# Order of the row scatter, its completion wait and the two per-head row gathers in the GpSimd cycle

A Trainium2 kernel in raw Bass, reviewed for correctness before it was run.

## The reference

~~~python
import numpy as np
import jax
import jax.numpy as jnp
def _softmax(x, axis=-1):
    return jax.nn.softmax(x, axis=axis)
def _gelu(x):
    return jax.nn.gelu(x, approximate=True)
def _silu(x):
    return jax.nn.silu(x)
def _sigmoid(x):
    return jax.nn.sigmoid(x)
def _layernorm(x, axis=-1, eps=1e-05):
    m = jnp.mean(x, axis=axis, keepdims=True)
    v = jnp.var(x, axis=axis, keepdims=True)
    return (x - m) / jnp.sqrt(v + eps)
def _scatter_add(tgt, idx, src, axis=0):
    return tgt.at[idx].add(src)
def _segment_sum(src, seg, n):
    return jax.ops.segment_sum(src, seg, n)
kernel_name = 'mk_conv_preact_d2_conv_nchw1024_r4_456f6f'
def setup_inputs(seed: int=0):
    np.random.seed(seed)
    _w = jnp.asarray
    def _rec_inputs():
        import jax
        import jax.numpy as jnp
        _gk = jax.random.key(seed)
        x = -7.109e-05 + 0.9999 * jax.random.normal(jax.random.fold_in(_gk, 1), (16, 256, 32, 32), jnp.float32)
        return x
    x = _rec_inputs()
    def _L0_conv_setup():
        import jax, jax.numpy as jnp
        import numpy as np
        key = jax.random.key(seed)
        ks = jax.random.split(key, 7)
        B, C, H, W = (16, 256, 32, 32)
        E, R = (8, 16)
        return {'x': jax.random.normal(ks[0], (B, C, H, W), dtype=jnp.float32), 'W1': jax.random.normal(ks[1], (E, R, C), dtype=jnp.float32) * 0.03, 'b1': jax.random.normal(ks[2], (E, R), dtype=jnp.float32) * 0.01, 'W2': jax.random.normal(ks[3], (E, C, R), dtype=jnp.float32) * 0.03, 'b2': jax.random.normal(ks[4], (E, C), dtype=jnp.float32) * 0.01, 'Wg': jax.random.normal(ks[5], (E, C), dtype=jnp.float32) * 0.03, 'bg': jax.random.normal(ks[6], (E,), dtype=jnp.float32) * 0.01}
    _L0_conv_all = _L0_conv_setup()
    _L0_conv_in = {k: v for k, v in _L0_conv_all.items() if k in ('W1', 'b1', 'W2', 'b2', 'Wg', 'bg')}
    del _L0_conv_all
    def _L1_conv_setup():
        import jax, jax.numpy as jnp
        import numpy as np
        from jax import lax
        C1 = 256
        C2 = 256
        D_STATE = 8
        HEADS = 2
        D_INNER = 256
        D_HEAD = D_INNER // HEADS
        def _mobius_perm(mobius, H, W):
            ys, xs = jnp.meshgrid(jnp.linspace(-1.0, 1.0, H), jnp.linspace(-1.0, 1.0, W), indexing='ij')
            z = (xs + 1j * ys).reshape(-1).astype(jnp.complex64)
            perms = []
            for h in range(mobius.shape[0]):
                a, b, c, d = (mobius[h, 0], mobius[h, 1], mobius[h, 2], mobius[h, 3])
                s = jnp.sqrt(jnp.clip(jnp.abs(a * d - b * c), 0.001))
                a, b, c, d = (a / s, b / s, c / s, d / s)
                w = (a * z + b) / (c * z + d + 1e-06)
                score = jnp.real(w) + 1.3 * jnp.imag(w)
                perms.append(jnp.argsort(score))
            return jnp.stack(perms, 0)
        def _gather_last(v, idx):
            return jnp.take_along_axis(v, jnp.broadcast_to(idx, v.shape[:-1] + (idx.shape[-1],)), axis=-1)
        def _selective_scan(x, dt, A, Bt, Ct, D):
            Bsz, Hh, Dh, N = x.shape
            S = A.shape[-1]
            dA = jnp.exp(dt[:, :, None, :] * A[None, :, :, None])
            dB = dt[:, :, None, :] * Bt
            def step(h, inp):
                dA_t, dB_t, x_t, C_t = inp
                h = dA_t[:, :, None, :] * h + dB_t[:, :, None, :] * x_t[..., None]
                y_t = jnp.einsum('bhds,bhs->bhd', h, C_t)
                return (h, y_t)
            h0 = jnp.zeros((Bsz, Hh, Dh, S), x.dtype)
            inputs = (jnp.moveaxis(dA, -1, 0), jnp.moveaxis(dB, -1, 0), jnp.moveaxis(x, -1, 0), jnp.moveaxis(Ct, -1, 0))
            _, ys = lax.scan(step, h0, inputs)
            return jnp.moveaxis(ys, 0, -1) + D[None, :, None, None] * x
        key = jax.random.key(seed)
        ks = jax.random.split(key, 8)
        S = D_STATE
        x = jax.random.normal(ks[0], (8, C1, 32, 32), jnp.float32)
        in_proj_w = jax.random.normal(ks[1], (3 * D_INNER, C1), jnp.float32) / np.sqrt(C1)
        in_proj_b = jnp.zeros((3 * D_INNER,), jnp.float32)
        dw_w = jax.random.normal(ks[2], (D_INNER, 1, 3), jnp.float32) / np.sqrt(3.0)
        dw_b = jnp.zeros((D_INNER,), jnp.float32)
        dbc_w = jax.random.normal(ks[3], (HEADS * (1 + 2 * S), D_INNER), jnp.float32) / np.sqrt(D_INNER)
        dbc_b = jnp.zeros((HEADS * (1 + 2 * S),), jnp.float32)
        A_log = jnp.log(jnp.tile(jnp.arange(1, S + 1, dtype=jnp.float32), (HEADS, 1)))
        Dparam = jnp.ones((HEADS,), jnp.float32)
        mobius = jnp.tile(jnp.array([[1.0, 0.0, 0.0, 1.0]], jnp.float32), (HEADS, 1)) + 0.05 * jax.random.normal(ks[4], (HEADS, 4), jnp.float32)
        out_proj_w = jax.random.normal(ks[5], (C2, D_INNER), jnp.float32) / np.sqrt(D_INNER)
        out_proj_b = jnp.zeros((C2,), jnp.float32)
        return dict(x=x, in_proj_w=in_proj_w, in_proj_b=in_proj_b, dw_w=dw_w, dw_b=dw_b, dbc_w=dbc_w, dbc_b=dbc_b, A_log=A_log, Dparam=Dparam, mobius=mobius, out_proj_w=out_proj_w, out_proj_b=out_proj_b)
    _L1_conv_all = _L1_conv_setup()
    _L1_conv_in = {k: v for k, v in _L1_conv_all.items() if k in ('in_proj_w', 'in_proj_b', 'dw_w', 'dw_b', 'dbc_w', 'dbc_b', 'A_log', 'Dparam', 'mobius', 'out_proj_w', 'out_proj_b')}
    del _L1_conv_all
    return {'x': x, 'L0_conv_W1': _L0_conv_in['W1'], 'L0_conv_b1': _L0_conv_in['b1'], 'L0_conv_W2': _L0_conv_in['W2'], 'L0_conv_b2': _L0_conv_in['b2'], 'L0_conv_Wg': _L0_conv_in['Wg'], 'L0_conv_bg': _L0_conv_in['bg'], 'L1_conv_in_proj_w': _L1_conv_in['in_proj_w'], 'L1_conv_in_proj_b': _L1_conv_in['in_proj_b'], 'L1_conv_dw_w': _L1_conv_in['dw_w'], 'L1_conv_dw_b': _L1_conv_in['dw_b'], 'L1_conv_dbc_w': _L1_conv_in['dbc_w'], 'L1_conv_dbc_b': _L1_conv_in['dbc_b'], 'L1_conv_A_log': _L1_conv_in['A_log'], 'L1_conv_Dparam': _L1_conv_in['Dparam'], 'L1_conv_mobius': _L1_conv_in['mobius'], 'L1_conv_out_proj_w': _L1_conv_in['out_proj_w'], 'L1_conv_out_proj_b': _L1_conv_in['out_proj_b']}
def reference(x, L0_conv_W1, L0_conv_b1, L0_conv_W2, L0_conv_b2, L0_conv_Wg, L0_conv_bg, L1_conv_in_proj_w, L1_conv_in_proj_b, L1_conv_dw_w, L1_conv_dw_b, L1_conv_dbc_w, L1_conv_dbc_b, L1_conv_A_log, L1_conv_Dparam, L1_conv_mobius, L1_conv_out_proj_w, L1_conv_out_proj_b):
    import jax
    import jax.numpy as jnp
    def _L0_conv_ref(x, W1, b1, W2, b2, Wg, bg):
        import jax, jax.numpy as jnp
        import numpy as np
        y = jnp.mean(x, axis=(2, 3))
        gate = jax.nn.softmax(y @ Wg.T + bg, axis=1)
        h = jax.nn.relu(jnp.einsum('bc,erc->ber', y, W1) + b1)
        s = jnp.einsum('ber,ecr->bec', h, W2) + b2
        scale = jax.nn.sigmoid(jnp.einsum('bec,be->bc', s, gate))
        return x * scale[:, :, None, None]
    def _L1_conv_ref(x, in_proj_w, in_proj_b, dw_w, dw_b, dbc_w, dbc_b, A_log, Dparam, mobius, out_proj_w, out_proj_b):
        import jax, jax.numpy as jnp
        import numpy as np
        from jax import lax
        C1 = 256
        C2 = 256
        D_STATE = 8
        HEADS = 2
        D_INNER = 256
        D_HEAD = D_INNER // HEADS
        def _mobius_perm(mobius, H, W):
            ys, xs = jnp.meshgrid(jnp.linspace(-1.0, 1.0, H), jnp.linspace(-1.0, 1.0, W), indexing='ij')
            z = (xs + 1j * ys).reshape(-1).astype(jnp.complex64)
            perms = []
            for h in range(mobius.shape[0]):
                a, b, c, d = (mobius[h, 0], mobius[h, 1], mobius[h, 2], mobius[h, 3])
                s = jnp.sqrt(jnp.clip(jnp.abs(a * d - b * c), 0.001))
                a, b, c, d = (a / s, b / s, c / s, d / s)
                w = (a * z + b) / (c * z + d + 1e-06)
                score = jnp.real(w) + 1.3 * jnp.imag(w)
                perms.append(jnp.argsort(score))
            return jnp.stack(perms, 0)
        def _gather_last(v, idx):
            return jnp.take_along_axis(v, jnp.broadcast_to(idx, v.shape[:-1] + (idx.shape[-1],)), axis=-1)
        def _selective_scan(x, dt, A, Bt, Ct, D):
            Bsz, Hh, Dh, N = x.shape
            S = A.shape[-1]
            dA = jnp.exp(dt[:, :, None, :] * A[None, :, :, None])
            dB = dt[:, :, None, :] * Bt
            def step(h, inp):
                dA_t, dB_t, x_t, C_t = inp
                h = dA_t[:, :, None, :] * h + dB_t[:, :, None, :] * x_t[..., None]
                y_t = jnp.einsum('bhds,bhs->bhd', h, C_t)
                return (h, y_t)
            h0 = jnp.zeros((Bsz, Hh, Dh, S), x.dtype)
            inputs = (jnp.moveaxis(dA, -1, 0), jnp.moveaxis(dB, -1, 0), jnp.moveaxis(x, -1, 0), jnp.moveaxis(Ct, -1, 0))
            _, ys = lax.scan(step, h0, inputs)
            return jnp.moveaxis(ys, 0, -1) + D[None, :, None, None] * x
        Bsz, _, H, W = x.shape
        N = H * W
        heads, S = A_log.shape
        d_inner = dw_w.shape[0]
        d_head = d_inner // heads
        xz = jax.nn.silu(jnp.einsum('oc,bchw->bohw', in_proj_w, x) + in_proj_b[None, :, None, None])
        x_ssm, res, gate = jnp.split(xz, 3, axis=1)
        xf = x_ssm.reshape(Bsz, d_inner, N)
        xf = lax.conv_general_dilated(xf, dw_w, (1,), [(1, 1)], dimension_numbers=('NCH', 'OIH', 'NCH'), feature_group_count=d_inner) + dw_b[None, :, None]
        xf = jax.nn.silu(xf)
        x_h = xf.reshape(Bsz, heads, d_head, N)
        perm = _mobius_perm(mobius, H, W)
        x_h = _gather_last(x_h, perm[None, :, None, :])
        dbc = (jnp.einsum('oc,bcn->bon', dbc_w, xf) + dbc_b[None, :, None]).reshape(Bsz, heads, 1 + 2 * S, N)
        dt = jax.nn.softplus(dbc[:, :, 0])
        B_t = dbc[:, :, 1:1 + S]
        C_t = dbc[:, :, 1 + S:]
        dt = _gather_last(dt, perm[None, :, :])
        B_t = _gather_last(B_t, perm[None, :, None, :])
        C_t = _gather_last(C_t, perm[None, :, None, :])
        A = -jnp.exp(A_log)
        y_h = _selective_scan(x_h, dt, A, B_t, C_t, Dparam)
        inv = jnp.argsort(perm, axis=-1)
        y_h = _gather_last(y_h, inv[None, :, None, :])
        y = y_h.reshape(Bsz, d_inner, H, W)
        y = y * jax.nn.silu(gate) + res
        return jax.nn.silu(jnp.einsum('oc,bchw->bohw', out_proj_w, y) + out_proj_b[None, :, None, None])
    def _gn(v, G=32, eps=1e-05):
        B_, C_, H_, W_ = v.shape
        g = v.reshape(B_, G, C_ // G, H_, W_)
        m = jnp.mean(g, axis=(2, 3, 4), keepdims=True)
        s = jnp.var(g, axis=(2, 3, 4), keepdims=True)
        return ((g - m) / jnp.sqrt(s + eps)).reshape(v.shape)
    def _ln_c(v, eps=1e-06):
        m = jnp.mean(v, axis=1, keepdims=True)
        s = jnp.var(v, axis=1, keepdims=True)
        return (v - m) / jnp.sqrt(s + eps)
    def _ln_t(v, eps=1e-05):
        m = jnp.mean(v, axis=-1, keepdims=True)
        s = jnp.var(v, axis=-1, keepdims=True)
        return (v - m) / jnp.sqrt(s + eps)
    def _to_tokens(v):
        B_, C_, H_, W_ = v.shape
        return v.reshape(B_, C_, H_ * W_).transpose(0, 2, 1)
    def _from_tokens(t, like):
        B_, C_, H_, W_ = like.shape
        return t.transpose(0, 2, 1).reshape(B_, C_, H_, W_)
    x = x + _L0_conv_ref(_gn(x), L0_conv_W1, L0_conv_b1, L0_conv_W2, L0_conv_b2, L0_conv_Wg, L0_conv_bg)
    x = x + _L1_conv_ref(_gn(x), L1_conv_in_proj_w, L1_conv_in_proj_b, L1_conv_dw_w, L1_conv_dw_b, L1_conv_dbc_w, L1_conv_dbc_b, L1_conv_A_log, L1_conv_Dparam, L1_conv_mobius, L1_conv_out_proj_w, L1_conv_out_proj_b)
    return x
_drawn_inputs = setup_inputs
def setup_inputs(seed=0):
    import zlib
    import numpy as np
    out = dict(_drawn_inputs(seed))
    spreads = {'L1_conv_in_proj_b': (0.0, 0.311),
     'L1_conv_dw_b': (0.0, 0.8),
     'L1_conv_dbc_b': (0.0, 0.8),
     'L1_conv_Dparam': (1.0, 0.6),
     'L1_conv_out_proj_b': (0.0, 0.1)}
    factors = {'L0_conv_W1': 64.0,
     'L0_conv_b1': 64.0,
     'L0_conv_W2': 64.0,
     'L0_conv_b2': 64.0,
     'L0_conv_Wg': 64.0,
     'L0_conv_bg': 64.0,
     'L1_conv_A_log': 8.0,
     'L1_conv_mobius': 8.0}
    for name, (base, spread) in spreads.items():
        noise = np.random.default_rng([zlib.crc32(name.encode()), seed]).standard_normal(out[name].shape)
        drawn = base * np.exp(spread * noise) if base else spread * noise
        out[name] = jnp.asarray(drawn.astype(out[name].dtype))
    for name, factor in factors.items():
        out[name] = (out[name] * factor).astype(out[name].dtype)
    return out
~~~

## The kernel before

This version passed the check below.

Parts that the change does not touch are left out, as marked.

~~~python
import numpy as np
from contextlib import ExitStack
import concourse.bass as bass
from concourse import mybir
F32 = mybir.dt.float32
U32 = mybir.dt.uint32
ALU = mybir.AluOpType
ACT = mybir.ActivationFunctionType
AX = mybir.AxisListType
P = 128
B, C, IMG = 16, 256, 32
N = IMG * IMG
CT = C // P
H, S = 2, 8
E, R = 8, 16
NB = 2
PH = B // NB
NT = N // P
L = 16
CPT = P // L
NC = N // L
K1 = 1 + 2 * S
ROW = NB * (P + K1)
XROW = NB * (P + S + 1)
CROW = NB * (1 + S)
Q = NB * NT
HALF = 512
EPS = 1e-5
SEG, CUM = 0, Q * L
EEW = CUM + Q
ARG, BETWEEN, CTURN = EEW, EEW + 2 * Q, EEW + 3 * Q
D_CHUNK, D_UPTO, D_BLOCK, D_W = 0, NT, 2 * NT, 3 * NT
CONST_WIDTHS = dict(ident=P, after=P, upto=P, ones=P, fromstart=L, chunk=CPT, causal=P // 2, diag=L, gridcol=2 * NT,
                    block=P, behind=P, earlier=CPT, again=H * Q, own=NT, carry=P,
                    before=P, group=P)
SETUP_ONLY = ("before", "group")
CONST_AT = {}
# ... lines 38 to 41 left out
SETUP_W = sum(CONST_WIDTHS[_name] for _name in SETUP_ONLY)
CONST_W = _at - SETUP_W
PRM_P, PRM_S, PRM_B, PRM_BIAS, PRM_W = 0, 2, 4, 6, 12
GROUPS = ((0, 2 * NB), (2 * NB, B - 2 * NB))
# ... lines 46 to 65 left out
def build(nc, x_d, w1g_d, b1g_d, w2_d, b2_d, inw_d, inb_d, dww_d, dwb_d, dbcw_d, dbcb_d, alog_d,
          alogt_d, dpar_d, mob_d, outw_d, outb_d, const_d, out_d):
    with ExitStack() as ctx:
        def sb(name, width, dt=F32):
            return ctx.enter_context(nc.sbuf_tensor(name, [P, width], dt))
        def sem(name):
            return ctx.enter_context(nc.semaphore(name))
# ... lines 73 to 76 left out
        xt_d = nc.dram_tensor("xt_scratch", [H * N, ROW], F32)
        yt_d = nc.dram_tensor("yt_scratch", [H * N, NB * P], F32)
        cd_d = nc.dram_tensor("cd_scratch", [H * N, S * NB], F32)
        HK = H * K1
        XB = 3
# ... lines 82 to 112 left out
        W_OFF = S * EEW
        HQ = H * Q
        DO, DN, UPTO = (k * HQ for k in (10, 11, 12))
        U = CT * B
        W1G, B1G, W2, B2 = 0, 272, 408, 664
        BN, A_SUM, A_SQ, MEAN, SQ, T, SQR = 2048, 2432, 2448, 2464, 2496, 2528, 2560
        VAR, MG, TMP, SC, RSTD, A_, B_, HID = 2688, 2720, 2752, 2784, 2816, 2848, 2880, 2912
        GROUP_AT = 3200
        STAGED = (xb[0], xb[1], xb[2], gt, big, xp, gt, big)
        BY_ACT = 4
        TIES, LATER, BASE, RANK = 16, 32, 48, 64
        ROW_TILES = 4
        INB, DWW, DWB, OUTB, DBCB, ANEG, DPAR, MOB, ANEGT = 0, 6, 12, 14, 16, 50, 66, 68, 84
        pj = [ctx.enter_context(nc.psum_tensor(f"pj{i}", [P, HALF], F32)) for i in range(4)]
        tp = [ctx.enter_context(nc.psum_tensor(f"tp{i}", [P, HALF], F32)) for i in range(2)]
        sg = ctx.enter_context(nc.psum_tensor("sg", [P, HALF], F32))
        st = ctx.enter_context(nc.psum_tensor("st", [P, HALF], F32))
# ... lines 130 to 178 left out
        y_full, y_drained = sem("y_full"), sem("y_drained")
        stage_ready = sem("stage_ready")
        conv_step = [sem(f"conv_step{ct}") for ct in range(CT)]
        xf_ready = sem("xf_ready")
        sp_v = sem("sp_v")
        sp_a = sem("sp_a")
        r_ready = sem("r_ready")
        sg_full = sem("sg_full")
        ee_ready = sem("ee_ready")
        w_ready = sem("w_ready")
        bc_step = sem("bc_step")
        bblk_ready = sem("bblk_ready")
        cblk_ready = sem("cblk_ready")
        m_step = sem("m_step")
        mblk_ready = sem("mblk_ready")
        st_full = sem("st_full")
        scan_step = sem("scan_step")
        carry_ready = sem("carry_ready")
        carry_full = sem("carry_full")
        states_ready = sem("states_ready")
        g_ready = sem("g_ready")
        z_ready = sem("z_ready")
        out_ready = sem("out_ready")
        pool_passed = sem("pool_passed")
        A_U, R_U, G_U, E_U, O_U = NB * 4, H * NB * 2, NB * 4, NB * 4, NB * 4
        X_U, Y_U = NB * NT, NB * H * 2
        BIAS_TILES = NT // 2
        BIAS_U = 1 + NT // BIAS_TILES
        def wait(eng, semaphore, value):
            if isinstance(value, int) and value <= 0:
                return
            eng.wait_ge(semaphore, value)
        def first(i):
            return isinstance(i, int) and i == 0
        def last_phase(i):
            return isinstance(i, int) and i == PH - 1
        def ends_next(i):
            return isinstance(i, int) and i >= PH - 2
        def residual_at(i):
            return stage if last_phase(i) else rs
        def x_loads(i):
            return 16 * (1 + i // XB)
        def x_landed(i, b):
            return x_in[i][b] if i < XB else staged_in[i - XB][b]
        def staged(i, b, ct, off=0, n=N):
            return v(STAGED[i], (b * CT + ct) * N + off, (1, n))
        def comparison(h, j, off, n):
            if j < ROW_TILES:
                tensor, at = ((crow, 2 * N), (mblk, 0))[h]
                at += sum(N - k * P for k in range(j)) // 2
                off -= j * P
            else:
                tensor, at = (bblk, cblk)[h], (j - ROW_TILES) * (N - ROW_TILES * P) // 2
                off -= ROW_TILES * P
            return v(tensor, at + off // 2, (1, n // 2)).bitcast(mybir.dt.bfloat16)
        def x_view(par, b, ct, off=0, n=N):
            return v(xb[par], (b * CT + ct) * N + off, (1, n))
        x_dram = x_d.rearrange("b (t p) n -> p b t n", p=P)
        out_dram = out_d.rearrange("b (t p) n -> p b t n", p=P)
        block = ctx.enter_context(nc.Block())
        @block.sync
        def _(sp):
            def load_x(i, par, b):
                at = i * NB + b
                sp.dma_start(v(xb[par], b * CT * N, (CT * N, 1), (N, CT), (1, N)), x_dram[:, at:at + 1]).then_inc(x_in[par][b], 16)
            def load_for_statistics(i):
                for b in range(NB):
                    if i < XB:
                        load_x(i, i, b)
                    else:
                        at = i * NB + b
                        sp.dma_start(v(STAGED[i], b * CT * N, (N, CT), (1, N)), x_dram[:, at]).then_inc(staged_in[i - XB][b], 16)
            sp.dma_start(v(small, MOB, (1, 8)), bass.AP(mob_d.tensor, 0, [[0, P], [1, 8]])).then_inc(grid_in, 16)
            sp.dma_start(cst[:, :], const_d[:, P:CONST_W]).then_inc(grid_in, 16)
            sp.dma_start(v(dw, HK, (1, P)), const_d[:, 0:P]).then_inc(grid_in, 16)
            load_for_statistics(0)
            load_for_statistics(1)
            sp.dma_start(v(inw, 0, (3 * C, CT), (1, 3 * C)), inw_d).then_inc(proj_in, 16)
            for ct in range(CT):
                sp.dma_start(v(dw, (1 - ct) * (HK + P), (1, HK)), dbcw_d[:, ct]).then_inc(proj_in, 16)
            load_for_statistics(2)
            load_for_statistics(3)
            sp.dma_start(v(outw, 0, (C, CT), (1, C)), outw_d).then_inc(proj_in, 16)
            load_for_statistics(4)
            load_for_statistics(5)
            for i in (6, 7):
                sp.wait_ge(stats_done, i - 2)
                sp.wait_ge(stats_done_a, min(i - 2, BY_ACT) * NB)
                load_for_statistics(i)
            def store_c(i):
                sp.wait_ge(rows_scattered, 256 * (i + 1))
                sp.dma_start(bass.AP(cd_d, 0, [[S * NB, P], [P * S * NB, H * NT], [1, S * NB]]),
                             bass.AP(xt_d, NB * (P + 1 + S), [[ROW, P], [P * ROW, H * NT], [1, S * NB]])).then_inc(c_stored, 16)
            def load_rows(i):
                if first(i):
                    sp.wait_ge(stats_done, 6)
                else:
                    sp.wait_ge(r_full, 2 * H * i)
                sp.dma_start(v(cn, 0, (CROW, H * NT), (1, CROW)),
                             bass.AP(xt_d, NB * (P + S), [[ROW, P], [P * ROW, H * NT], [1, CROW]])).then_inc(dbc_rows_in, 16)
                def by_places(h, off, width):
                    return (v(xp, h * NT * XROW + off, (XROW, NT), (1, width)),
                            bass.AP(xt_d, h * N * ROW + off, [[NT * ROW, P], [ROW, NT], [1, width]]))
                for h in range(H):
                    sp.dma_start(*by_places(h, NB * P, NB * (S + 1))).then_inc(dbc_rows_in, 16)
                for h in range(H):
                    sp.dma_start(*by_places(h, 0, NB * P)).then_inc(x_rows_in[h], 16)
            def load_c(i):
                sp.wait_ge(c_stored, 16 * (i + 1))
                if not first(i):
                    sp.wait_ge(y_full, i * Y_U)
                run = NT * L * S * NB
                for h in range(H):
                    sp.dma_start(v(crow, h * run, (1, run)), bass.AP(cd_d, h * CPT * run, [[run, CPT], [0, L], [1, run]])).then_inc(crow_in[h], 16)
            def store_y(i, h):
                sp.wait_ge(r_drained, i * R_U + (h + 1) * 4)
                for b, p0, parts, to in ((0, 0, P, 0), (1, 0, P // 2, P // 2), (1, P // 2, P // 2, 0)):
                    sp.dma_start(bass.AP(yt_d, (h * N + to * NT) * NB * P + b * P, [[NT * NB * P, parts], [NB * P, NT], [1, P]]),
                                 v(rs, h * NT * NB * P + b * P, (NB * P, NT), (1, P), parts=parts, p0=p0)).then_inc(y_stored[h], 16)
            def store_out(i, b):
                sp.wait_ge(out_ready, (i * NB + b + 1) * CT)
                at = i * NB + b
                sp.dma_start(out_dram[:, at:at + 1], v(xb[i % XB], b * CT * N, (CT * N, 1), (N, CT), (1, N))).then_inc(out_stored[i % XB][b], 16)
            def cycle(i):
                if 0 < i < PH - 2:
                    for b in range(NB):
                        sp.wait_ge(out_stored[(i - 1) % XB][b], 16 * ((i - 1) // XB + 1))
                        load_x(i + 2, (i + 2) % XB, b)
                for h in range(H):
                    store_y(i, h)
                if i < PH - 1:
                    store_c(i + 1)
                    load_rows(i + 1)
                    load_c(i + 1)
                for b in range(NB):
                    store_out(i, b)
            store_c(0)
            load_rows(0)
            load_c(0)
            for i in range(PH):
                cycle(i)
            for i in range(PH - XB, PH):
                for b in range(NB):
                    sp.wait_ge(out_stored[i % XB][b], 16 * (i // XB + 1))
        @block.gpsimd
        def _(pool):
            def hold(semaphore, value):
                if isinstance(value, int) and value <= 0:
                    return
                pool.wait_ge(semaphore, value)
                pool.sem_inc(pool_passed, 1)
            def scale_x(i, images=range(NB)):
                if i < NB:
                    hold(scales_ready, 1)
                else:
                    hold(pcur_ready, i + 1)
                par = i % XB
                for b in images:
                    hold(x_in[par][b], x_loads(i))
                    params = v(pcur, (par * NB + b) * PRM_W, (1, PRM_W))
                    for ct in range(CT):
                        last = nc.gpsimd.tensor_scalar(x_view(par, b, ct), x_view(par, b, ct),
                                                       params[:, PRM_P + ct:PRM_P + ct + 1],
                                                       params[:, PRM_B + ct:PRM_B + ct + 1], ALU.mult, ALU.add)
                    last.then_inc(x_scaled, 1)
            def scatter(i):
                for nt in range(NT):
                    if nt % BIAS_TILES == 0:
                        hold(stage_ready, i * BIAS_U + 2 + nt // BIAS_TILES)
                    if nt == 0:
                        hold(dbc_rows_in, 16 * (1 + H) * i)
                        for h in range(H):
                            hold(x_rows_in[h], 16 * i)
                        hold(c_stored, 16 * i)
                    for h in range(H):
                        k = h * NT + nt
                        pool.indirect_dma_start(
                            out=xt_d.ap(), out_offset=bass.IndirectOffsetOnAxis(ap=idx[:, k:k + 1], axis=0),
                            in_=v(stage, (nt * H + h) * ROW, (1, ROW)), in_offset=None).then_inc(rows_scattered, 16)
            def scattered(i):
                hold(rows_scattered, 256 * (i + 1))
            def gather(i, h):
                hold(y_stored[h], 48 * (i + 1))
                if h == 0:
                    hold(w_ready, H * (i + 1))
                for nt in range(NT):
                    k = h * NT + nt
                    pool.indirect_dma_start(
                        out=v(crow, k * NB * P, (1, NB * P)), out_offset=None, in_=yt_d.ap()[0:(h + 1) * N],
                        in_offset=bass.IndirectOffsetOnAxis(ap=idx[:, k:k + 1], axis=0)).then_inc(y_gathered[h], 16)
                if h == H - 1:
                    hold(y_gathered[0], 128 * (i + 1))
                    hold(y_gathered[1], 128 * (i + 1))
            def cycle(i):
                if 0 < i < PH - 2:
                    scale_x(i + 2, (0,))
                if i < PH - 1:
                    scatter(i + 1)
                if i < PH - 2:
                    scale_x(i + 2, (1,) if i else range(NB))
                if i < PH - 1:
                    scattered(i + 1)
                for h in range(H):
                    gather(i, h)
            def spread(h):
                nc.gpsimd.tensor_tensor(v(mblk, h * N, (P, NT), (1, P)), v(bc8, 7 * H * NT + h * NT, (1, NT), (0, P)),
                                        const("ident", (0, NT), (1, P)), ALU.mult).then_inc(diag_ready, 1)
            def compare(h, j):
                mine = v(m16, h * NT + j, (1, 1))
                lo, hi = ROW_TILES * P, j * P + P
                def row(a, b):
                    return v(crow, h * N + a, (1, b - a))
                last = nc.gpsimd.tensor_scalar(comparison(h, j, lo, hi - lo), row(lo, hi), mine, None, ALU.is_gt)
                if j < NT - 1:
                    nc.gpsimd.tensor_scalar(comparison(h, j, hi, N - hi), row(hi, N), mine, None, ALU.is_ge)
                else:
                    last.then_inc(compared, 1)
            nc.gpsimd.memset(onesb[:, :], 1.0)
            for h in range(H):
                for j in range(NT):
                    nc.gpsimd.memset(v(m16, BASE + h * NT + j, (1, 1)), float(h * N + (N - j * P if j < ROW_TILES else 0)))
            nc.gpsimd.memset(v(m16, LATER, (1, H * NT)), 0.0)
            nc.gpsimd.memset(v(rs, BN, (1, CT * B * 12)), 0.0).then_inc(pool_set, 1)
            hold(grid_in, 3 * 16)
            hold(scores_ready, 1)
            for h in range(H):
                spread(h)
            scale_x(0, (1,))
            hold(score_rows_out, 1)
            for h in range(H):
                for j in range(ROW_TILES, NT):
                    compare(h, j)
                scale_x(1, (h,))
            hold(ranks_ready, 1)
            scatter(0)
            scattered(0)
            for i in range(PH):
                cycle(i)
        @block.scalar
        def _(act):
            def bcast(src, n):
                return bass.AP(src.tensor, 0, [[0, P], [1, n]])
            act.dma_start(v(rseg, 0, (1, P)), const_d[:, CONST_W:CONST_W + P]).then_inc(weights_in, 16)
            act.dma_start(v(rs, GROUP_AT, (1, P)), const_d[:, CONST_W + P:CONST_W + 2 * P]).then_inc(weights_in, 16)
            act.dma_start(v(rs, W1G, (136, CT), (1, 136)), w1g_d).then_inc(weights_in, 16)
            act.dma_start(v(rs, B1G, (1, 136), parts=1), b1g_d).then_inc(weights_in, 16)
            act.dma_start(v(rs, W2, (1, C)), w2_d).then_inc(weights_in, 16)
            act.dma_start(v(rs, B2, (1, C), parts=E), b2_d).then_inc(weights_in, 16)
            act.dma_start(v(small, ANEG, (1, 16)), bcast(alog_d, 16)).then_inc(weights_in, 16)
            act.dma_start(v(small, ANEGT, (1, H)), alogt_d).then_inc(weights_in, 16)
            act.dma_start(v(small, INB, (1, 6)), inb_d).then_inc(weights_in, 16)
            act.wait_ge(mob_v, 1)
            nc.scalar.activation(v(small, MOB + 10, (1, 2)), v(small, MOB + 8, (1, 2)), ACT.Sqrt).then_inc(setup_a, 1)
            nc.scalar.preload_act_table_set("natural_log_exp_and_others")
            def statistics(i, b):
                image = i * NB + b
                spare = v(xf[b], 0, (1, N)), v(xf[b], N, (1, N))
                wait(act, stats_done_a, image - 1)
                act.wait_ge(x_landed(i, b), 16)
                src = staged(i, b, 1)
                nc.scalar.activation(spare[0], src, ACT.Identity, accum_out=v(rs, A_SUM + image, (1, 1)))
                nc.scalar.activation(spare[1], src, ACT.Square, accum_out=v(rs, A_SQ + image, (1, 1))).then_inc(stats_done_a, 1)
            def deviation(g, given):
                lo, n = GROUPS[g]
                variance = v(rs, VAR + lo, (B, CT), (1, n))
                nc.scalar.preload_act_table_set("sqrt_and_others")
                act.wait_ge(chain_v, g * V_CHAIN + given)
                nc.scalar.activation(variance, variance, ACT.Sqrt).then_inc(chain_a, 1)
            def softmax(g):
                n = GROUPS[g][1]
                act.wait_ge(chain_v, g * V_CHAIN + V_MAX)
                nc.scalar.activation(v(rs, HID, (1, E), parts=n), v(rs, HID, (1, E), parts=n), ACT.Exp,
                                     bias=v(rs, HID + 140, (1, 1), parts=n), accum_out=v(rs, HID + 141, (1, 1), parts=n)).then_inc(chain_a, 1)
            def sigmoid(g):
                lo, n = GROUPS[g]
                act.wait_ge(chain_p, g * P_CHAIN + P_EXPERT)
                nc.scalar.activation(v(rs, SC + lo, (B, CT), (1, n)), v(pj[3] if g else st, 0, (n, CT), (1, n)), ACT.Exp,
                                     scale=-1.0).then_inc(chain_a, 1)
            for i in range(2):
                for b in range(NB):
                    statistics(i, b)
            act.wait_ge(weights_in, 9 * 16)
            nc.scalar.activation(v(small, ANEG, (1, 16)), v(small, ANEG, (1, 16)), ACT.Exp).then_inc(setup_a, 1)
            nc.scalar.activation(v(small, ANEGT, (1, H)), v(small, ANEGT, (1, H)), ACT.Exp).then_inc(setup_a, 1)
            act.dma_start(v(small, DPAR, (1, 2)), bcast(dpar_d, 2)).then_inc(proj_in, 16)
            act.dma_start(v(small, DBCB, (1, H * K1)), bcast(dbcb_d, H * K1)).then_inc(proj_in, 16)
            act.dma_start(v(small, DWW, (1, 6)), dww_d).then_inc(proj_in, 16)
            act.dma_start(v(small, DWB, (1, 2)), dwb_d).then_inc(proj_in, 16)
            act.dma_start(v(small, OUTB, (1, 2)), outb_d).then_inc(proj_in, 16)
            act.wait_ge(score_rows, 1)
            for k in range(4):
                nc.scalar.copy(v(crow, k * HALF, (1, HALF)), pj[k][:, :])
            nc.scalar.copy(v(m16, 0, (1, H * NT)), v(sg, 0, (1, H * NT))).then_inc(score_rows_out, 1)
            deviation(0, V_VAR)
            nc.scalar.preload_act_table_set("natural_log_exp_and_others")
            softmax(0)
            statistics(2, 0)
            sigmoid(0)
            statistics(2, 1)
            deviation(0, V_VAR2)
            act.wait_ge(scales_ready, 1)
            nc.scalar.activation(x_view(0, 0, 1), x_view(0, 0, 1), ACT.Identity, bias=v(pcur, PRM_B + 1, (1, 1)),
                                 scale=v(pcur, PRM_P + 1, (1, 1))).then_inc(x_first, 1)
            statistics(3, 0)
            nc.scalar.preload_act_table_set("silu_and_others")
            act.wait_ge(proj_in, 9 * 16)
            def bias(par, b, ot):
                return v(pcur, (par * NB + b) * PRM_W + PRM_BIAS + ot, (1, 1))
            def project(i, par, b, ot):
                act.wait_ge(pcur_ready, i + 1)
                if b or not first(i):
                    act.wait_ge(conv_step[ot], (i * NB + b) * 3)
                for nt in range(2):
                    k = b * 4 + ot * 2 + nt
                    act.wait_ge(a_full, i * A_U + k + 1)
                    nc.scalar.activation(v(xs, ot * (N + 2) + 1 + nt * HALF, (1, HALF)), pj[k % 4][:, :], ACT.Silu,
                                         bias=bias(par, b, ot)).then_inc(a_drained, 1)
            def first_tap(i, b, ot):
                act.wait_ge(a_drained, i * A_U + b * 4 + ot * 2 + 2)
                wait(act, x_full, (i - 1) * X_U + (b + 1) * NT)
                nc.scalar.activation(v(xf[b], ot * N, (1, N)), v(xs, ot * (N + 2), (1, N)), ACT.Copy,
                                     scale=v(small, DWW + ot * 3, (1, 1))).then_inc(conv_step[ot], 1)
            def convolved(i, b):
                for ot in range(CT):
                    act.wait_ge(conv_step[ot], (i * NB + b + 1) * 3)
                    nc.scalar.activation(v(xf[b], ot * N, (1, N)), v(xf[b], ot * N, (1, N)), ACT.Silu,
                                         bias=v(small, DWB + ot, (1, 1))).then_inc(xf_ready, 1)
            def softplus(i):
                if not first(i):
                    nc.scalar.preload_act_table_set("natural_log_exp_and_others")
                act.wait_ge(sp_v, i * 10 + 1)
                nc.scalar.activation(v(dts, 64, (1, 64)), v(dts, 0, (1, 64)), ACT.Exp, scale=-1.0).then_inc(sp_a, 1)
                act.wait_ge(sp_v, i * 10 + 2)
                nc.scalar.activation(v(dts, 192, (1, 64)), v(dts, 128, (1, 64)), ACT.Ln).then_inc(sp_a, 1)
            def decays(i, h):
                act.wait_ge(sg_full, i * H + h + 1)
                wait(act, w_ready, i * H + h)
                wait(act, states_ready, (i * H + h - 1) * NT)
                if first(i) and h == 0:
                    act.wait_ge(stats_done, PH)
                for b in range(NB):
                    half = dict(parts=P // NB, p0=b * (P // NB))
                    nc.scalar.activation(v(dcy, h * D_W, (1, D_W), **half), v(sg, ARG + b * NT, (Q, 3), (1, NT), **half), ACT.Exp,
                                         scale=v(small, ANEGT + h, (1, 1), **half))
                for s in range(S):
                    last = nc.scalar.activation(v(big, s * EEW, (1, EEW)), v(sg, 0, (1, EEW)), ACT.Exp,
                                                scale=v(small, ANEG + h * S + s, (1, 1)))
                last.then_inc(ee_ready, 1)
            def rows_out(i, b, tiles=range(NT)):
                if b == 0 and tiles[0] == 0:
                    wait(act, rows_scattered, 256 * i)
                for nt in tiles:
                    act.wait_ge(x_full, i * X_U + b * NT + nt + 1)
                    o = nt * H * ROW
                    nc.scalar.copy(v(stage, o + b * P, (ROW, H), (1, P)), v(tp[nt % 2], 0, (P + HK, H), (1, P)))
                    nc.scalar.copy(v(stage, o + NB * P + b, (ROW, H), (NB, K1)),
                                   v(tp[nt % 2], P, (K1, H), (1, K1))).then_inc(x_drained, 1)
            def result(i, h, half):
                if h == 0 and half == 0:
                    wait(act, out_ready, i * NB * CT)
                if first(i) and h == 1 and half == 0:
                    act.wait_ge(params_ready, 1)
                act.wait_ge(r_full, (i * H + h) * 2 + half + 1)
                for b in range(NB):
                    nc.scalar.copy(v(rs, (h * NT + half * 4) * NB * P + b * P, (NB * P, 4), (1, P)),
                                   v(pj[2 * half + b], 0, (P, 4), (1, P))).then_inc(r_drained, 1)
            def gate(i, par, units):
                for k in units:
                    b, ct, nt = k // 4, k // 2 % 2, k % 2
                    if k == 0:
                        wait(act, o_full, i * O_U)
                        if first(i):
                            act.wait_ge(stats_done, 7)
                            act.wait_ge(pcur_ready, 2)
                    act.wait_ge(g_full, i * G_U + k + 1)
                    nc.scalar.activation(v(gt, (b * CT + ct) * N + nt * HALF, (1, HALF)), pj[k % 4][:, :], ACT.Silu,
                                         bias=bias(par, b, 4 + ct)).then_inc(g_drained, 1)
            def gate_again(i, b, ct):
                act.wait_ge(g_drained, i * G_U + b * 4 + ct * 2 + 2)
                g = v(gt, (b * CT + ct) * N, (1, N))
                nc.scalar.activation(g, g, ACT.Silu).then_inc(g_ready, 1)
            def residual(i, par, units=range(E_U)):
                if not last_phase(i):
                    for h in range(H):
                        act.wait_ge(y_stored[h], 48 * (i + 1))
                elif units[0] == 0:
                    act.wait_ge(rows_scattered, 256 * PH)
                for k in units:
                    ct, b, nt = k // 4, k // 2 % 2, k % 2
                    act.wait_ge(e_full, i * E_U + k + 1)
                    nc.scalar.activation(v(residual_at(i), (b * CT + ct) * N + nt * HALF, (1, HALF)), pj[k % 4][:, :], ACT.Silu,
                                         bias=bias(par, b, 2 + ct)).then_inc(e_drained, 1)
            def output(i, units):
                for k in units:
                    b, ot, nt = k // 4, k // 2 % 2, k % 2
                    if k % 4 == 0:
                        act.wait_ge(z_ready, i * 4 + 3 + b)
                    act.wait_ge(o_full, i * O_U + k + 1)
                    nc.scalar.activation(v(rs, (b * CT + ot) * N + nt * HALF, (1, HALF)), pj[k % 4][:, :], ACT.Silu,
                                         bias=v(small, OUTB + ot, (1, 1))).then_inc(o_drained, 1)
            def cycle(i):
                par = i % XB
                more, beyond = i < PH - 1, i < PH - 2
                if more:
# ... lines 583 to 649 left out
        def _(dve):
# ... lines 651 to 840 left out
            AXO, UO, WO, LO, MO = (k * 2 * HQ for k in range(5))
            DB, DBE, CS = 0, Q * S, 2 * Q * S
# ... lines 843 to 942 left out
            def token_weights(i, h):
# ... lines 944 to 947 left out
                W = v(big, W_OFF, (Q * L, S), (L, Q), (1, L))
# ... lines 949 to 1369 left out
def kernel(**inputs):
# ... lines 1371 to 1383 left out
    arrays = dict(
# ... lines 1385 to 1396 left out
        alogt=np.ascontiguousarray(np.tile(w[L1 + "A_log"].reshape(H, S).T, (NB * CPT, 1))),
# ... lines 1398 to 1404 left out
    for name, a in arrays.items():
        a = np.ascontiguousarray(a)
        feeds[f"in_{name}"] = a
        args.append(nc.dram_tensor(f"in_{name}", a.shape, mybir.dt.from_np(a.dtype), kind="ExternalInput").ap())
    out = nc.dram_tensor("out_0", (B, C, N), F32, kind="ExternalOutput").ap()
# ... lines 1410 to 1413 left out
~~~

## The change

The GpSimd queue issues the scatter of the next phase's token rows, then gathers the current phase's scan output back into raster order, one gather per head. The change issues head 0's gather right after the scatter has been issued, and only then waits for the scatter to land. Head 0's rows can therefore move while the scatter is still draining. Head 1's gather and the final completion waits follow as before.

~~~diff
--- before.py
+++ after.py
@@ -375,12 +375,12 @@
                 if i < PH - 1:
                     scatter(i + 1)
                 if i < PH - 2:
                     scale_x(i + 2, (1,) if i else range(NB))
+                gather(i, 0)
                 if i < PH - 1:
                     scattered(i + 1)
-                for h in range(H):
-                    gather(i, h)
+                gather(i, 1)
             def spread(h):
                 nc.gpsimd.tensor_tensor(v(mblk, h * N, (P, NT), (1, P)), v(bc8, 7 * H * NT + h * NT, (1, NT), (0, P)),
                                         const("ident", (0, NT), (1, P)), ALU.mult).then_inc(diag_ready, 1)
             def compare(h, j):
~~~

## The check

The check is the build for the chip, then a run in the instruction-level simulator with its race detector on. The run must end, and the outputs must be finite and agree with the reference within bounds. The ways it can end:

A. it passes
B. a data race: two accesses to the same memory (SBUF, PSUM or DRAM) that nothing orders, a PSUM bank conflict among them
C. a semaphore race: a wait that different increments can meet, or an increment or clear that is not ordered with a wait and can change what the wait sees
D. deadlock or hang: instructions wait on each other for ever, whether the build finds the cycle, the simulator stops, or the run times out
E. NaN or inf turns up in an output or on the way
F. wrong values: finite, but they differ from the reference by more than the check allows
G. a read of memory that was never written or still holds another tile's data, or an access out of bounds
H. the build refuses the kernel: no space, an operand or instruction that the hardware rules do not allow, or a check of the builder such as low-precision accumulation
I. the chip stops the program with an error

## The review, before the run

**What moves.** In `cycle(i)` the Pool holds were scattered(i+1), y_stored[0], w_ready, y_stored[1], y_gathered[0], y_gathered[1]. They are now y_stored[0], w_ready, scattered(i+1), y_stored[1], and the same two at the end. The one ordering edge lost is from completion of the scatter(i+1) DMAs to the start of the gather(i,0) DMAs. The Trainium skill ("DMA: Bandwidth & Descriptors") says a shared queue does not order two DMAs, so these sets must be treated as concurrent.

**Footprints of the overlapping DMAs.** The scatter reads `stage` and `idx` and writes `xt_d`. Head 0's gather reads `yt_d.ap()[0:(h+1)*N]`, that is rows 0 to N-1, reads `idx`, and writes `crow[0:2048]`. Only `idx` is shared, and both sides read it. No race arises here.

**`crow`.** `load_c(i)` fills 2 × 2048 elements, and each head's readers of its C rows must finish before its gather overwrites them. `hold(w_ready, H * (i + 1))` still precedes head 0's DMAs. The refill in `load_c(i+1)` waits for `y_full` at (i+1)·8, a full phase covering both heads. Safe.

**`yt_d`.** Head 0's rows are guarded by `hold(y_stored[h], 48 * (i + 1))`, which matches three DMAs of 16. `store_y(i,1)` may still be writing, but it writes rows N to 2N-1, outside the gather's AP. That overlap was already possible. `store_y(i+1,0)` sits behind `load_c(i+1)` and its `y_full` wait, so it cannot overwrite rows being gathered.

**`stage` and `xt_d` after the lost edge.** Each visible reuse has its own wait:
- `rows_out(i+2)` waits `rows_scattered` at 256·(i+2).
- `residual` in the last phase waits 256·PH before writing `stage`.
- `store_c(i+1)` waits 256·(i+2), and `load_rows(i+1)` follows it in the SP queue.
- scatter(i+2) follows the Pool's own `scattered(i+1)`.

Head 1's gather still comes after `scattered`. A hidden consumer that waits for the whole phase of y therefore keeps the old edge through `y_gathered[1]`.

**Deadlock.** The Pool now blocks on `y_stored[0]` before it blocks on `rows_scattered`. All 16 scatter DMAs are already issued, so their 16·16 = 256 increments need nothing further from the Pool. `store_c(i+1)`, which waits for them, stands after both `store_y(i,·)` in the SP queue. `y_stored[0]` needs `r_drained` at 8i+4, which is result(i,0). Head 0's gather did not move ahead of any Pool DMA or `scale_x` that an upstream engine could need. No cycle appears.

**Semaphore counts.** `y_gathered[h]` receives 8·16 = 128 per phase and is waited at 128·(i+1). Gather(i+1,0) needs `store_y(i+1,0)`, hence `y_full` for phase i, hence the earlier consumer's wait has passed. Scatter(i+2)'s increments of `rows_scattered` remain behind `stage_ready`, `c_stored` and `scattered(i+1)`. Moving the w_ready hold earlier adds no new increment that could meet it.

**Boundary trips.** At i = 0, `scale_x(2, range(NB))` still runs before the gathers. At i = PH-1 there is no scatter, and the sequence is gather 0 then gather 1, as before.

**Queue load.** Up to 16 scatters and 8 gathers are in flight, 24 against 16 before. At 128 rows each that is 3072 row descriptors per side. If the carveout is 16 KiB, over 16 partitions it holds 16384 descriptors of 16 bytes, so capacity is likely not a concern.

**Least trusted place.** `pool_passed` is incremented in every `hold`. A hidden waiter on an exact count would now see a different hold behind that number. No visible engine waits on it, and the skip for `value <= 0` makes it a poor counter, so it looks like a carrier for the wait. The per-cycle total is unchanged. The hidden tensor and vector streams are the remaining doubt.

**Numerics.** No arithmetic, index or layout changes.

A 0.90, B 0.04, C 0.02, D 0.02, E 0.003, F 0.007, G 0.003, H 0.005, I 0.002

Forecast: A

## The result

The version passed the check.

## An earlier try

An earlier version of this change failed with a semaphore race:

~~~text
SemaphoreRace: Pool (I-618) waits for semaphore $114 rows_scattered >= 640, which can be met by Pool (I-563) (incremented it to 528), Pool (I-566) (incremented it to 544), Pool (I-569) (incremented it to 560), Pool (I-572) (incremented it to 576), Pool (I-575) (incremented it to 592), Pool (I-578) (incremented it to 608), Pool (I-581) (incremented it to 624), Pool (I-584) (incremented it to 640) and also by Pool (I-589) (incremented it to 656), Pool (I-592) (incremented it to 672), Pool (I-595) (incremented it to 688), Pool (I-598) (incremented it to 704), Pool (I-601) (incremented it to 720), Pool (I-604) (incremented it to 736), Pool (I-607) (incremented it to 752), Pool (I-610) (incremented it to 768): on hardware the wait may pass after either.
~~~

From that version to this one:

~~~diff
--- before.py
+++ after.py
@@ -349,20 +349,20 @@
                         hold(dbc_rows_in, 16 * (1 + H) * i)
                         for h in range(H):
                             hold(x_rows_in[h], 16 * i)
                         hold(c_stored, 16 * i)
                     for h in range(H):
                         k = h * NT + nt
                         pool.indirect_dma_start(
                             out=xt_d.ap(), out_offset=bass.IndirectOffsetOnAxis(ap=idx[:, k:k + 1], axis=0),
                             in_=v(stage, (nt * H + h) * ROW, (1, ROW)), in_offset=None).then_inc(rows_scattered, 16)
-            def scattered(i, open=0):
-                hold(rows_scattered, 256 * (i + 1) - open)
+            def scattered(i):
+                hold(rows_scattered, 256 * (i + 1))
             def gather(i, h):
                 hold(y_stored[h], 48 * (i + 1))
                 if h == 0:
                     hold(w_ready, H * (i + 1))
                 for nt in range(NT):
                     k = h * NT + nt
                     pool.indirect_dma_start(
                         out=v(crow, k * NB * P, (1, NB * P)), out_offset=None, in_=yt_d.ap()[0:(h + 1) * N],
                         in_offset=bass.IndirectOffsetOnAxis(ap=idx[:, k:k + 1], axis=0)).then_inc(y_gathered[h], 16)
@@ -370,20 +370,18 @@
                     hold(y_gathered[0], 128 * (i + 1))
                     hold(y_gathered[1], 128 * (i + 1))
             def cycle(i):
                 if 0 < i < PH - 2:
                     scale_x(i + 2, (0,))
                 if i < PH - 1:
                     scatter(i + 1)
                 if i < PH - 2:
                     scale_x(i + 2, (1,) if i else range(NB))
-                if i < PH - 1:
-                    scattered(i + 1, 128)
                 gather(i, 0)
                 if i < PH - 1:
                     scattered(i + 1)
                 gather(i, 1)
             def spread(h):
                 nc.gpsimd.tensor_tensor(v(mblk, h * N, (P, NT), (1, P)), v(bc8, 7 * H * NT + h * NT, (1, NT), (0, P)),
                                         const("ident", (0, NT), (1, P)), ALU.mult).then_inc(diag_ready, 1)
             def compare(h, j):
                 mine = v(m16, h * NT + j, (1, 1))
~~~

## Why

The change removes one ordering. `gather(i, 0)` no longer waits for `scattered(i + 1)`, so head 0's eight gathers may be in flight together with the sixteen scatters of phase i+1.

**Memory.** A scatter reads `stage` and writes `xt_d`. Head 0's gather reads `yt_d.ap()[0:(h + 1) * N]` and writes columns 0 to 2047 of `crow`. They share only `idx`, which both read. Two guards on the gather were not loosened:
- `hold(y_stored[h], 48 * (i + 1))` covers the three stores of 16 each.
- `hold(w_ready, H * (i + 1))` keeps the gather off `crow` until `w_ready` has been posted for both heads of the phase; by its name it marks the token weights as done, but its increments are in lines left out.

The refill in `load_c(i+1)` still waits for `y_full`. Without the `w_ready` hold, the visible lines alone would not show that the gather's writes stay behind the readers of the C rows (not run).

**Users of the scattered rows.** `store_c(i+1)` waits for `256 * (i + 2)` itself, and `load_rows(i+1)` stands behind it in the SP queue. `rows_out` and the last `residual` carry their own waits on `rows_scattered` before they rewrite `stage`. None of these relied on the gather coming later.

**The count on `rows_scattered`.** This is the place the earlier try decides. One phase issues 8 · 2 = 16 scatters of 16 each, which is 256. The earlier try put `scattered(i + 1, 128)` before head 0's gather, that is a wait for `256 * (i + 2) - 128`. The reported 640 is 768 − 128, so i = 1.

The message lists eight increments up to 640 and eight more up to 768, and says the wait may pass after either group. All sixteen were issued before the wait. Half the total therefore does not say which eight DMAs finished, and partial increments from several of them can add up to it. The Trainium skill ("DMA: Bandwidth & Descriptors") describes the same arithmetic: engines post their increments independently, and DMAs in flight on one semaphore fill each other's counts.

The present version has only the wait for the whole 256 · (i+2). It needs every increment issued so far. Scatter(i+2) comes after it in Pool order, so no later increment can help to meet it.

The two `y_gathered` holds are whole-total waits too. Each takes 8 · 16 = 128 per phase, and the holds stand after both gathers of the phase.

**Progress.** In the Pool's order, `scatter(i + 1)` is fully issued, then comes the hold on `y_stored[0]`, then `scattered(i + 1)`. In the SP's order, both `store_y(i, h)` come before `store_c(i + 1)`. The SP can therefore release `y_stored[0]` without anything the Pool issues after that hold, and the scatters finish without further Pool work. The rest of the chain to `y_stored[0]`, through `r_full`, is in lines left out; the earlier order had the same hold before both gathers and passed.

**What the evidence does not settle.** The tensor and vector streams are largely left out, so any reader of `y_gathered` there is covered only by the pass. The message names 640, and nothing shown explains why trip 0's half wait of 384 was not the one reported. No timing is shown, so whether the earlier gather saves time is open.

## On a chip

The order now permits 24 indirect DMAs on the Pool queue at once, sixteen scatters and eight gathers, where 16 was the earlier peak among these. The Trainium skill ("Debugging Trainium Hangs") lists too many descriptors for the Pool queue's SBUF carveout as a cause of hangs; the review's estimate assumes a 16 KiB carveout, and nothing shown tests it on a chip.

## The review in hindsight

The forecast was right. Two steps decided it. The first was the footprint check: "Only `idx` is shared, and both sides read it." The second was the progress check that all sixteen scatters are already issued, so that "their 16·16 = 256 increments need nothing further from the Pool".

The semaphore section has one thin spot. On `rows_scattered` it argues only that scatter(i+2)'s increments stay behind `stage_ready`, `c_stored` and `scattered(i+1)`. It does not say that the wait asks for all sixteen increments of its own phase. The earlier try failed on that property: no later phase was involved, only a threshold of half the phase. The number 256 is in the review under "Deadlock", so the step was one line away. Against the code in front of it the conclusion holds.

## What to carry to other kernels

When a completion wait on DMAs is moved or split, compare its threshold with the total of every increment issued before it. A wait for the whole total needs all of those increments, provided that no further increment can arrive before it passes. A wait for part of it, with all the DMAs in flight on one semaphore, can be met by different mixes of them; the one in the earlier try was reported as a race. When a wait is moved past other work, list what that work reads and writes beside what the wait protected, and check that every other user of the protected data has a wait of its own.
